# A change to a kernel

A Trainium2 kernel in raw Bass. Each change is traced through the code before it is run; then its result is given, and at the end why.

## The inputs

The reference program's inputs, by name, type and shape:

~~~text
x: float32 [128, 32, 512]
cond_128: float32 [128, 128]
fside_S_0: float32 [32]
L0_cond_weight: float32 [32, 8, 9]
L0_cond_c_weight: float32 [32, 128]
L0_ffn_base_W: float32 [512, 512]
L0_ffn_base_b: float32 [512]
L0_ffn_router_W: float32 [15, 512]
L0_ffn_router_b: float32 [15]
L0_ffn_A: float32 [8, 16, 512]
L0_ffn_B: float32 [8, 512, 16]
L0_ffn_expert_map: int32 [15]
~~~

## The kernel

This version passes the check below. Parts that the changes do not touch are left out, as marked.

~~~python
from contextlib import ExitStack
import concourse.bass as bass
from concourse import mybir
F32 = mybir.dt.float32
BF16 = mybir.dt.bfloat16
F32R = mybir.dt.float32r
I32 = mybir.dt.int32
ALU = mybir.AluOpType
ACT = mybir.ActivationFunctionType
AX_X = mybir.AxisListType.X
P = 128
N, C, L = 128, 32, 512
TAPS, GROUPS, PAD = 9, 4, 4
E, R = 8, 16
ROUTES = 2 * E - 1
TOP = E
LORA_SCALE = 32.0 / 16.0
LOWEST = -3.0e38
CG = C // GROUPS
BP = P // CG
Q = P // CG
TILES = N * C // P
BLK = L // BP
BLKI = BLK + 1
MK = BLK // 2
# ... lines 26 to 32 stand in the diff
FRONT = HR + ROUTES + 1
WIDE = FRONT + L
BANK = 512
HALF = L // 2
XRING = 4
URING = 4
UNROLL = 4
WARM_UP = 6
W_OWN, W_REACH, W_SUM, W_QUARTERS = (1, 2, 4, 7), (0, 3), (9, 10, 5, 8), (11, 6)
W_ALL = 12
COND = N + C + GROUPS + 2 * ROUTES
# ... lines 44 to 46 left out
S_OWN, S_SUM, S_QUARTERS, S_ALL = (0, 1, 5, 8), (2, 3, 6, 9), (4, 7), 10
S_PIECES = ((slice(0, 2), slice(1, 3), (0, 1)), (slice(2, 5), slice(9, 12), (4,)),
            (slice(5, 8), slice(4, 7), (2,)), (slice(8, 10), slice(7, 9), (3,)))
def build(nc, x_first, x_units, x_edges, x_rows, conv_w, wide_w, up_w, base_b, out):
    ctx = ExitStack()
    with ctx:
# ... lines 53 to 61 left out
        conv_hi = sb("conv_hi", [P, S_ALL, P], F32R)
        conv_lo = sb("conv_lo", [P, S_ALL, P], F32R)
        cond_t_sb = cond_in_sb[:, 0:N]
        cond_w_in_sb = cond_in_sb[:, N:N + C].rearrange("p (g o) -> p g o", g=GROUPS)
        conv_b_sb = cond_in_sb[:, N + C:N + C + GROUPS]
        router_b_sb = cond_in_sb[:, N + C + GROUPS:N + C + GROUPS + ROUTES]
        map_sb = cond_in_sb[:, N + C + GROUPS + ROUTES:].bitcast(I32)
        cond_w_sb = sb("cond_w_sb", [P, GROUPS, BP, CG])
        cond_sb = sb("cond_sb", [P, GROUPS, N])
# ... lines 71 to 73 left out
        base_b_sb = sb("base_b_sb", [P, L])
# ... lines 75 to 77 left out
        up_lo = sb("up_lo", [P, L], F32R)
# ... lines 79 to 84 left out
        first_terms = [sb(f"first_terms{i}", [P, 2, Q, MK]) for i in range(START - FIRST)]
        first_edges = sb("first_edges", [P, 2, Q, MK])
        terms = [sb(f"terms{i}", [P, 2, Q, MK]) for i in range(URING)]
        terms_hi = [sb(f"terms_hi{i}", [P, 2, Q, MK], F32R) for i in range(2)]
        terms_lo = [sb(f"terms_lo{i}", [P, 2, Q, MK], F32R) for i in range(2)]
        edges = [sb(f"edges{i}", [P, 2, Q, MK]) for i in range(2)]
        edge_hi = sb("edge_hi", [P, Q, MK], F32R)
        edge_lo = sb("edge_lo", [P, Q, MK], F32R)
# ... lines 93 to 110 left out
        conv_ps = conv_banks[:, :, :].rearrange("p h (j n k) -> p h j n k", j=2, k=MK)
        edge_bank = pb("edge_bank", [P, BANK])
        edge_ps = edge_bank[:, 0:Q * MK].rearrange("p (n k) -> p n k", k=MK)
        odd_bank = pb("odd_bank", [P, BANK])
# ... lines 115 to 117 left out
        cond_ps = edge_bank[:, :].rearrange("p (g n) -> p g n", g=GROUPS)
# ... lines 119 to 121 left out
        wide_in = [sem(f"wide_in{i}") for i in range(RUNS)]
        up_in = sem("up_in")
        base_b_in = sem("base_b_in")
# ... lines 125 to 129 left out
        first_terms_in = [sem(f"first_terms_in{i}") for i in range(START - FIRST)]
        first_edges_in = sem("first_edges_in")
        first_difference = [sem(f"first_difference{i}") for i in range(START - FIRST)]
# ... lines 133 to 138 left out
        up_hi_ready = sem("up_hi_ready")
        up_lo_ready = sem("up_lo_ready")
# ... lines 141 to 146 left out
        xr_loaded = [sem(f"xr_loaded{i}") for i in range(XRING)]
        stored = [sem(f"stored{i}") for i in range(XRING)]
        odd_ready = sem("odd_ready")
        differences_ready = sem("differences_ready")
# ... lines 151 to 154 left out
        edge_lo_ready = sem("edge_lo_ready")
        common_ready = sem("common_ready")
        own_ready = sem("own_ready")
        conv_done = sem("conv_done")
        y_rows_ready = sem("y_rows_ready")
# ... lines 160 to 165 left out
        linear_done = sem("linear_done")
        logits_ready = sem("logits_ready")
        top_ready = sem("top_ready")
# ... lines 169 to 175 left out
        hw_ready = sem("hw_ready")
        hwt_done = sem("hwt_done")
        hw_hi_ready = sem("hw_hi_ready")
        hw_lo_ready = sem("hw_lo_ready")
        out_done = sem("out_done")
        xr_biased = sem("xr_biased")
        out_added = sem("out_added")
# ... lines 183 to 185 left out
        def from_tile(t, least):
            return t >= least
        def up_to_tile(t, most):
            return t <= most
# ... lines 190 to 205 left out
        def _(sync):
            def load_wide(r):
                sync.dma_start(wide_sb[:, r, :], wide_w[:, r, :]).then_inc(wide_in[r], 16)
# ... lines 209 to 224 left out
                    .then_inc(edges_loaded[j], 16)
            for n, rows in enumerate(FIRST_ROWS):
                load_first_x(n, rows)
            load_conv(1)
            load_x(1)
            load_wide(0)
            load_wide(1)
            sync.wait_ge(x_first_in[1], 16)
            load_wide(2)
            load_wide(3)
# ... lines 235 to 251 stand in the diff
            sync.dma_start(xr[1][:, :], x_rows[1]).then_inc(xr_loaded[1], 16)
            load_terms(START + 2, 2)
            load_edges(START // 2 + 1, 1)
# ... lines 255 to 261 stand in the diff
                    i = (k + 1) % XRING
                    if from_tile(t, 3):
                        sync.wait_ge(stored[i], (t - 3 - i) * 4 + 16)
                    sync.dma_start(xr[i][:, :], x_rows[t + 1]).then_inc(xr_loaded[i], 16)
                if up_to_tile(t, TILES - 9):
                    sync.wait_ge(terms_lo_ready, t + 1)
                    load_terms(t + 8, k % URING)
                    if k % 2 == 0:
                        sync.wait_ge(edge_lo_ready, p + 1)
                        load_edges(p + 4, k // 2)
            steps_of(step)
            last = (TILES - 1) % XRING
            sync.wait_ge(out_added, TILES + 1)
# ... lines 275 to 279 left out
        def _(act):
# ... lines 281 to 292 left out
            def conv_high(piece):
# ... lines 294 to 296 left out
                nc.scalar.activation(conv_hi[:, split, :], conv_sb[:, own, :], ACT.Copy)\
                    .then_inc(conv_hi_ready, 1)
            def wide_high(runs):
                for r in runs:
                    act.wait_ge(wide_in[r], 16)
                    nc.scalar.activation(wide_hi[:, r, :], wide_sb[:, r, :], ACT.Copy)\
                        .then_inc(wide_hi_ready, 1)
            def bias_condition(groups, sums):
                act.wait_ge(cond_summed, sums)
# ... lines 306 to 308 left out
            def exponentials(t, k):
                act.wait_ge(top_ready, t + 1)
                nc.scalar.activation(minus_best[k % 2][:, :], top[k % 2][:, 0:1], ACT.Copy,
                                     scale=-1.0).then_inc(best_ready, 1)
                act.wait_ge(best_ready, t + 1)
                nc.scalar.activation(exps[k % 2][:, :], logits[k % 2][:, :], ACT.Exp,
                                     bias=minus_best[k % 2][:, 0:1],
                                     accum_out=total[k % 2][:, :]).then_inc(exps_ready, 1)
            def odd_up(t, i):
                act.wait_ge(terms_loaded[i], (t - START - i) * (16 // URING) + 16)
                if from_tile(t, START + 1):
                    act.wait_ge(differences_ready, t - START)
                nc.scalar.copy(odd_ps, terms[i][:, 1, :, :]).then_inc(odd_ready, 1)
            def terms_high(t, i):
                act.wait_ge(differences_ready, t - START + 1)
                if from_tile(t, START + 2):
                    act.wait_ge(conv_done, t - 1)
                nc.scalar.activation(terms_hi[i % 2][:, :, :, :], terms[i][:, :, :, :], ACT.Copy)\
                    .then_inc(terms_hi_ready, 1)
            def edge_high(p, j):
                act.wait_ge(edge_ready, p - START // 2 + 1)
                if from_tile(p, START // 2 + 1):
                    act.wait_ge(conv_done, p * 2 - 1)
                nc.scalar.activation(edge_hi[:, :, :], edges[j][:, 0, :, :], ACT.Copy)\
                    .then_inc(edge_hi_ready, 1)
            def y_high(t, k, tiles=1):
                act.wait_ge(y_ready, t + 1)
                if from_tile(t, 2):
                    act.wait_ge(linear_done, t - 1)
                nc.scalar.activation(y_hi[k % 2][:, :, :], y[k % 2][:, :, :], ACT.Copy)\
                    .then_inc(y_hi_ready, tiles)
            def hw_high(t, k):
                if from_tile(t, 2):
                    act.wait_ge(out_done, t - 1)
                act.wait_ge(hwt_done, t + 1)
                nc.scalar.activation(hw_hi[k % 2][:, :], hwt_of(t), ACT.Copy)\
                    .then_inc(hw_hi_ready, 1)
            act.wait_ge(cond_in, 16)
            cond_weights(slice(0, 1))
            cond_weights(slice(1, GROUPS))
            bias_condition(range(1), 1)
            conv_high(0)
            wide_high(range(RUNS))
# ... lines 352 to 381 stand in the diff
                        edge_high(p + 2, k // 2)
                if up_to_tile(t, TILES - 6):
                    odd_up(t + 5, (k + 1) % URING)
                if t == 1:
                    conv_high(2)
                    conv_high(3)
            steps_of(step)
            last = (TILES - 1) % XRING
            act.wait_ge(out_added, TILES + 2)
            act.dma_start(out[TILES - 1, :, HALF:], xr[last][:, HALF:]).then_inc(stored[last], 16)
        @block.gpsimd
        def _(pool):
# ... lines 394 to 396 left out
            nc.gpsimd.memset(ident[:, :], 0.0).then_inc(ident_zeroed, 1)
            pool.wait_ge(ident_zeroed, 1)
            nc.gpsimd.affine_select(out=ident[:, :], in_=ident[:, :], compare_op=ALU.not_equal,
                                    fill=1.0, base=0, pattern=[[-1, P]], channel_multiplier=1)\
                .then_inc(ident_ready, 1)
            def conv_low(piece):
                split, own, _ = S_PIECES[piece]
                pool.wait_ge(conv_hi_ready, piece + 1)
                nc.gpsimd.tensor_tensor(conv_lo[:, split, :], conv_sb[:, own, :],
# ... lines 406 to 412 stand in the diff
                pool.wait_ge(terms_hi_ready, t - START + 1)
                nc.gpsimd.tensor_tensor(terms_lo[i % 2][:, :, :, :], terms[i][:, :, :, :],
                                        terms_hi[i % 2][:, :, :, :].bitcast(F32), ALU.subtract)\
                    .then_inc(terms_lo_ready, 1)
            def edge(p, j):
                pool.wait_ge(edges_loaded[j], (p - START // 2 - j) * 8 + 16)
                nc.gpsimd.tensor_tensor(edges[j][:, 0, :, :], edges[j][:, 0, :, :],
                                        edges[j][:, 1, :, :], ALU.subtract).then_inc(edge_ready, 1)
            def edge_low(p, j):
                pool.wait_ge(edge_hi_ready, p - START // 2 + 1)
                nc.gpsimd.tensor_tensor(edge_lo[:, :, :], edges[j][:, 0, :, :],
                                        edge_hi[:, :, :].bitcast(F32), ALU.subtract)\
                    .then_inc(edge_lo_ready, 1)
# ... lines 426 to 430 left out
            def up_low():
                pool.wait_ge(up_scaled_ready, 1)
                pool.wait_ge(up_hi_ready, 1)
                nc.gpsimd.tensor_tensor(up_lo[:, :], up_scaled[:, :], up_hi[:, :].bitcast(F32),
                                        ALU.subtract).then_inc(up_lo_ready, 1)
# ... lines 436 to 438 left out
            nc.gpsimd.tensor_tensor(first_terms[0][:, 0, :, :], first_terms[0][:, 0, :, :],
                                    first_terms[0][:, 1, :, :], ALU.subtract)\
                .then_inc(first_difference[0], 1)
            pool.wait_ge(first_edges_in, 16)
            nc.gpsimd.tensor_tensor(first_edges[:, 0, :, :], first_edges[:, 0, :, :],
                                    first_edges[:, 1, :, :], ALU.subtract)\
                .then_inc(first_edge_ready, 1)
            conv_low(1)
            y_low(1, 1, 2)
# ... lines 448 to 471 stand in the diff
                    if k % 2 == 0:
# ... lines 473 to 478 stand in the diff
            def keep_warm(bank, count):
                for n in range(count):
                    nc.tensor.matmul(bank.rearrange("p (a n) -> p a n", n=P), zeros[:, :],
                                     zeros[:, :].unsqueeze(1).to_broadcast([P, BANK // P, P]),
                                     start=True, stop=True)
            def conv_first(t):
                own, reach = t % 2, 1 - t % 2
                nc.tensor.matmul(first_ps[:, t % 2, :, :], conv_sb[:, W_OWN[t], :],
                                 x_in[t][:, :, own:own + BLK], start=True, stop=False)
# ... lines 488 to 510 stand in the diff
            def linear(t, k, runs, banks=(FRONT_BANK, NEXT_BANK),
                       products=(HIGH, W_REST, Y_REST), last=(RUNS - 1, Y_REST)):
                for r in runs:
                    for product in products:
                        a, w = product
                        for b in banks:
                            columns = (0, FRONT + HALF) if b == FRONT_BANK else (FRONT + HALF, WIDE)
                            mm = nc.tensor.matmul(
                                sums_of(t, k)[:, b, 0:columns[1] - columns[0]], a[k % 2][:, r, :],
                                w[:, r, columns[0]:columns[1]],
                                start=r == 0 and product is HIGH,
                                stop=r == last[0] and product is last[1])
                return mm
            def cond_sums(groups, copies):
                pe.wait_ge(cond_w_ready, copies)
                if groups.start == 1:
                    pe.wait_ge(cond_biased, groups.start)
                if groups.start == 0:
                    pe.wait_ge(cond_in, 16)
                for g in groups:
                    mm = nc.tensor.matmul(cond_ps[:, g, :],
                                          cond_w_sb[:, g, :, :].rearrange("p r o -> p (r o)"),
                                          cond_t_sb[:, :], start=True, stop=True)
                mm.then_inc(cond_summed, 1)
# ... lines 535 to 540 stand in the diff
                    pe.wait_ge(ident_ready, 1)
                pe.wait_ge(hw_ready, t + 1)
                nc.tensor.transpose(hwt_of(t), hw[k % 2][:, :], ident[:, :])\
# ... lines 544 to 553 stand in the diff
                            first = FRONT if b == FRONT_BANK else 0
                            mm = nc.tensor.matmul(
                                sums_of(t, k)[:, b, first:first + HALF], a[k % 2][:, :],
                                w[:, b * HALF:(b + 1) * HALF], start=False, stop=True,
                                skip_group_check=True)
                    mm.then_inc(out_done, 1)
            pe.wait_ge(zeros_ready, 1)
            keep_warm(wide_ps[1][:, 1, :], WARM_UP)
            pe.wait_ge(conv_w_in[0], 16)
            for n, rows in enumerate(FIRST_ROWS):
                pe.wait_ge(x_first_in[n], 16)
                for j, block in ((W_OWN[0], 0), (W_REACH[0], 1)):
                    if n == 1 and block == 1:
                        cond_sums(range(1), 1)
                    mm = nc.tensor.matmul(first_ps[:, 0, rows, :], conv_sb[:, j, :],
                                          x_in[0][:, rows, block:block + BLK],
                                          start=j == W_OWN[0], stop=j == W_REACH[0])
            mm.then_inc(conv_done, 1)
# ... lines 572 to 574 left out
            cond_sums(range(1, GROUPS - 1), 2)
            def conv_whole(t):
                i, h = t - FIRST, t % 2
                pe.wait_ge(y_rows_ready, t - 1)
                pe.wait_ge(conv_w_in[2 + i], 16)
                pe.wait_ge(first_terms_in[i], 16)
                nc.tensor.matmul(conv_ps[:, h, 0, :, :], conv_sb[:, W_SUM[t], :],
                                 first_terms[i][:, 1, :, :], start=True, stop=True)
                pe.wait_ge(first_difference[i], 1)
                mm = nc.tensor.matmul(conv_ps[:, h, 1, :, :], conv_sb[:, W_OWN[t], :],
                                      first_terms[i][:, 0, :, :], start=True, stop=True)
                if h == 0:
                    pe.wait_ge(cond_biased, GROUPS)
                    pe.wait_ge(first_edge_ready, 1)
                    mm = nc.tensor.matmul(edge_ps, conv_sb[:, W_QUARTERS[t // 2], :],
                                          first_edges[:, 0, :, :], start=True, stop=True)
                mm.then_inc(conv_done, 1)
            def first_step():
                runs = range(RUNS)
                def high(r):
                    pe.wait_ge(wide_hi_ready, r + 1)
                    linear(0, 0, (r,), products=(HIGH,))
                def y_rest(r):
                    linear(0, 0, (r,), products=(Y_REST,))
                def w_rest(r):
                    pe.wait_ge(wide_lo_ready, r + 1)
                    linear(0, 0, (r,), products=(W_REST,))
                pe.wait_ge(y_hi_first, 1)
                high(0)
                cond_sums(range(GROUPS - 1, GROUPS), 2)
                high(1)
# ... lines 606 to 617 stand in the diff
                    linear(0, 0, runs[RUNS - 1:], (bank,), (W_REST,), (RUNS - 1, W_REST))\
                        .then_inc(done, 1)
                conv_whole(2)
            def second_step():
                runs = range(RUNS)
# ... lines 623 to 635 stand in the diff
                    pe.wait_ge(y_rows_ready, TILES)
                    linear(t, k, range(RUNS), (FRONT_BANK,)).then_inc(front_done, 1)
                    turn_hw(t - 1, k - 1)
                    linear(t, k, range(2), (NEXT_BANK,))
                    pe.wait_ge(y_lo_ready, t + 2)
                    pe.wait_ge(out_added, t - 1)
                    linear(t + 1, k + 1, range(RUNS), (FRONT_BANK,)).then_inc(front_done, 1)
                    up(t - 1, k - 1)
                    linear(t, k, range(2, RUNS), (NEXT_BANK,)).then_inc(linear_done, 1)
                elif t == TILES - 1:
                    turn_hw(t - 1, k - 1)
                    linear(t, k, range(3), (NEXT_BANK,))
                    turn_hw(t, k)
                    linear(t, k, range(3, RUNS), (NEXT_BANK,)).then_inc(linear_done, 1)
                    up(t - 1, k - 1, ((FRONT_BANK,), (NEXT_BANK,)))
                else:
                    up(t - 1, k - 1, ((FRONT_BANK,), (NEXT_BANK,)))
            def step(t, k, p, q):
                runs = range(RUNS)
                if t >= TILES - 2:
                    return last_steps(t, k)
                if t == 0:
                    first_step()
                elif t == 1:
                    second_step()
                else:
                    pe.wait_ge(out_added, t - 1)
                    pe.wait_ge(y_hi_ready, t + 1)
                    linear(t, k, runs, (FRONT_BANK,), (HIGH,))
                    linear(t, k, runs, (FRONT_BANK,), (W_REST,))
                    pe.wait_ge(y_lo_ready, t + 1)
# ... lines 667 to 681 stand in the diff
                    .then_inc(out_added, 1)
            def condition_first(t):
                dve.wait_ge(conv_done, t + 1)
                c = cond_sb[:, t, 0:Q]
                nc.vector.tensor_tensor(
                    y_rows[t % 2][:, :, :, :],
                    first_ps[:, t % 2, :, :].rearrange("p n (k a) -> p n a k", a=2),
                    c.unsqueeze(2).unsqueeze(3).to_broadcast([P, Q, 2, MK]), ALU.add)\
                    .then_inc(y_rows_ready, 1)
            def condition(t, g, q):
                h = g % 2
                shared, other = 1 - h, h
                rows = y_rows[h]
                dve.wait_ge(conv_done, t + 1)
                c = cond_sb[:, g, bass.ds(q * Q, Q)]
                nc.vector.tensor_tensor(rows[:, :, shared, :], conv_ps[:, h, 0, :, :],
                                        c.unsqueeze(2).to_broadcast([P, Q, MK]), ALU.add)\
                    .then_inc(common_ready, 1)
                dve.wait_ge(common_ready, t - FIRST + 1)
                nc.vector.tensor_tensor(rows[:, :, other, :], conv_ps[:, h, 1, :, :],
                                        rows[:, :, shared, :], ALU.add).then_inc(own_ready, 1)
            def reach(t, g):
                h = g % 2
                shared = 1 - h
                rows = y_rows[h]
                reached = slice(EDGE, P) if h == 0 else slice(0, EDGE)
                dve.wait_ge(own_ready, t - FIRST + 1)
                nc.vector.tensor_tensor(rows[reached, :, shared, :], edge_ps[reached],
                                        rows[reached, :, shared, :], ALU.add)\
                    .then_inc(y_rows_ready, 1)
            def difference(t, i):
                dve.wait_ge(odd_ready, t - START + 1)
                nc.vector.tensor_tensor(terms[i][:, 0, :, :], terms[i][:, 0, :, :], odd_ps,
                                        ALU.subtract).then_inc(differences_ready, 1)
            def choose(t, k):
                i = k % 2
                dve.wait_ge(front_done, t + 1)
                nc.vector.tensor_tensor(logits[i][:, :], sums_of(t, k)[:, 0, HR:HR + ROUTES],
                                        router_b_sb[:, :], ALU.add).then_inc(logits_ready, 1)
            def best(t, k):
                i = k % 2
                nc.vector.max(top[i][:, :], logits[i][:, :]).then_inc(top_ready, 1)
            def mark(t, k):
                i = k % 2
                nc.vector.match_replace(rest_of(t, k), top[i][:, :], logits[i][:, :], LOWEST)\
                    .then_inc(rest_ready, 1)
            def weigh(t, k):
                i = k % 2
                dve.wait_ge(exps_ready, t + 1)
                dve.wait_ge(rest_ready, t + 1)
                nc.vector.scalar_tensor_tensor(out=weight_of(t, k), in0=rest_of(t, k),
                                               scalar=LOWEST, in1=exps[i][:, :],
                                               op0=ALU.is_equal, op1=ALU.mult)\
                    .then_inc(weight_ready, 1)
                nc.vector.reciprocal(inv[i][:, :], total[i][:, :]).then_inc(inv_ready, 1)
                dve.wait_ge(weight_ready, t + 1)
                nc.vector.tensor_tensor(spread[i][:, :, :], is_expert[:, :, :],
                                        weight_of(t, k).unsqueeze(1).to_broadcast([P, E, ROUTES]),
                                        ALU.mult).then_inc(spread_ready, 1)
                dve.wait_ge(spread_ready, t + 1)
                nc.vector.tensor_reduce(expert_w[i][:, :], spread[i][:, :, :], AX_X, ALU.add)\
                    .then_inc(expert_w_ready, 1)
                if from_tile(t, 2):
                    dve.wait_ge(hwt_done, t - 1)
                dve.wait_ge(inv_ready, t + 1)
                dve.wait_ge(expert_w_ready, t + 1)
                nc.vector.scalar_tensor_tensor(
                    out=hw[i][:, :].rearrange("p (e r) -> p e r", e=E),
                    in0=sums_of(t, k)[:, 0, 0:HR].rearrange("p (e r) -> p e r", e=E),
                    scalar=inv[i][:, 0:1],
                    in1=expert_w[i][:, :].unsqueeze(2).to_broadcast([P, E, R]),
                    op0=ALU.mult, op1=ALU.mult).then_inc(hw_ready, 1)
            def turn(t, k):
                dve.wait_ge(y_rows_ready, t + 1)
                if from_tile(t, 3):
                    dve.wait_ge(y_lo_ready, t - 1)
                nc.vector.transpose(
                    y[k % 2][:, :, :].rearrange("p r (n o) -> p n r o", n=Q),
                    y_rows[k % 2][:, :, :, :].rearrange("p n a k -> p n (a k)"))\
                    .then_inc(y_ready, 1)
            def hw_low(t, k):
                dve.wait_ge(hw_hi_ready, t + 1)
                if from_tile(t, 2):
                    dve.wait_ge(out_done, t - 1)
                nc.vector.tensor_tensor(hw_lo[k % 2][:, :], hwt_of(t),
                                        hw_hi[k % 2][:, :].bitcast(F32), ALU.subtract)\
                    .then_inc(hw_lo_ready, 1)
# ... lines 769 to 786 left out
            turn(0, 0)
# ... lines 788 to 792 left out
            dve.wait_ge(cond_biased, 2)
            condition_first(1)
            turn(1, 1)
            choose(0, 0)
            dve.wait_ge(logits_ready, 1)
            best(0, 0)
            dve.wait_ge(top_ready, 1)
            mark(0, 0)
            dve.wait_ge(first_terms_in[1], 16)
# ... lines 802 to 822 stand in the diff
                    dve.wait_ge(top_ready, 2)
# ... lines 824 to 836 stand in the diff
                    choose(t, k)
                    dve.wait_ge(logits_ready, t + 1)
                    best(t, k)
                    dve.wait_ge(top_ready, t + 1)
                    mark(t, k)
                    weigh(t, k)
                    hw_low(t - 1, k - 1)
                    add_out(t - 2, (k - 2) % UNROLL)
                    return
                if t == TILES:
                    hw_low(t - 1, k - 1)
# ... lines 848 to 866 stand in the diff
            for t in range(TILES - 2, TILES):
                for b in range(2):
                    half = xr[t % XRING][:, b * HALF:(b + 1) * HALF]
                    dve.wait_ge(out_done, TILES - 1 + (t - TILES + 2) * 2 + b)
                    nc.vector.tensor_tensor(half, linear_sums(t, t % UNROLL)[:, b, :], half,
                                            ALU.add).then_inc(out_added, 1)
def kernel(x, cond_128, fside_S_0, L0_cond_weight, L0_cond_c_weight, L0_ffn_base_W, L0_ffn_base_b,
           L0_ffn_router_W, L0_ffn_router_b, L0_ffn_A, L0_ffn_B, L0_ffn_expert_map):
    import numpy as np
    from concourse import bacc
    from concourse.bass_utils import run_bass_kernel_spmd
    x = np.asarray(x)
    quads = np.pad(x, ((0, 0), (0, 0), (PAD + BP // 2, 2 * BP)))
    quads = quads.reshape(N // Q, Q, GROUPS, CG, -1).transpose(0, 2, 1, 3, 4)
    blocks = []
    for g in range(GROUPS):
        first = (1 - g % 2) * BP // 2
        own = quads[:, g, :, :, first:first + BLKI * BP].reshape(N // Q, Q, CG, BLKI, BP)
        blocks.append(own.transpose(0, 4, 2, 1, 3).reshape(N // Q, P, Q, BLKI))
    blocks = np.stack(blocks, axis=1)
    units, edges = [], []
    for g in range(0, GROUPS, 2):
        even, odd = blocks[:, g], blocks[:, g + 1]
        units += [np.stack([even[..., 0:BLK:2], even[..., 1:BLK:2]], axis=2),
                  np.stack([odd[..., 2:BLKI:2], odd[..., 1:BLKI:2]], axis=2)]
        edges.append(np.stack([
            np.concatenate([even[:, :EDGE, :, 2:BLKI:2], odd[:, EDGE:, :, 0:BLK:2]], axis=1),
            np.concatenate([even[:, :EDGE, :, 1:BLK:2], odd[:, EDGE:, :, 1:BLKI:2]], axis=1)],
            axis=2))
    units = np.stack(units[:GROUPS], axis=1).reshape(TILES, P, 2, Q, MK)
    edges = np.stack(edges, axis=1).reshape(TILES // 2, P, 2, Q, MK)
    w = np.asarray(L0_cond_weight)
    conv = np.zeros((W_ALL, BP, CG, BP, CG), w.dtype)
    for g in range(GROUPS):
        own_w = w[g * CG:(g + 1) * CG].transpose(2, 1, 0)
        later = g % 2 * BP // 2
        for s in range(BP):
            for r in range(BP):
                tap = s - r + later
                if 0 <= tap < TAPS:
                    conv[W_OWN[g], s, :, r] = conv[W_SUM[g], s, :, r] = own_w[tap]
                tap += BP if g % 2 == 0 else -BP
                if 0 <= tap < TAPS:
                    for i in W_REACH[g:g + 1] + (W_SUM[g], W_QUARTERS[g // 2]):
                        conv[i, s, :, r] = own_w[tap]
    def by_position(a):
        a = np.asarray(a).reshape(-1, MK, 2, BP // 4, RUNS)
        return a.transpose(3, 2, 1, 4, 0).reshape(P, RUNS, -1)
    columns = [by_position(L0_ffn_A), by_position(L0_ffn_router_W), by_position(L0_ffn_base_W)]
    columns[1] = np.pad(columns[1], ((0, 0), (0, 0), (0, FRONT - HR - ROUTES)))
    given = {
        "x_first": blocks[0, 0:FIRST],
        "x_units": units[FIRST:],
        "x_edges": edges[FIRST // 2:],
        "x_rows": x.reshape(N // Q, Q, GROUPS, CG, L).transpose(0, 2, 1, 3, 4).reshape(TILES, P, L),
        "conv_w": np.concatenate([np.asarray(cond_128).T, np.asarray(L0_cond_c_weight).T,
                                  np.tile(np.asarray(fside_S_0).reshape(GROUPS, CG).T, (BP, 1)),
                                  np.tile(np.asarray(L0_ffn_router_b), (P, 1)),
                                  np.tile(np.asarray(L0_ffn_expert_map).view(np.float32), (P, 1)),
                                  conv.reshape(W_ALL, P, P).transpose(1, 0, 2).reshape(P, -1)],
# ... lines 927 to 933 stand in the diff
    for name, a in given.items():
        a = np.ascontiguousarray(a)
        arrays[name] = a
        args.append(nc.dram_tensor(name, a.shape, mybir.dt.from_np(a.dtype),
                                   kind="ExternalInput").ap())
    out = nc.dram_tensor("out", (TILES, P, L), F32, kind="ExternalOutput").ap()
    build(nc, *args, out)
    r = run_bass_kernel_spmd(nc, [arrays], core_ids=[0])
    rows = r.results[0]["out"].reshape(N // Q, GROUPS, Q, CG, L)
    return rows.transpose(0, 2, 1, 3, 4).reshape(N, C, L)
~~~

## The check

Each version is built for the chip and then run in the instruction-level simulator with its race detector on. The run must end, and the outputs must be finite and agree with the reference within bounds. A version can fail by a data race, a semaphore race, a deadlock, NaN or inf, wrong values, a read of memory that it has not written, or a refusal by the build. The simulator fills memory that was never written with NaN and refuses most reads of bytes that still belong to an earlier tile.

## Change 1, to the kernel above

~~~diff
--- before.py
+++ after.py
@@ -26,7 +26,7 @@
 EDGE = P // 2
 START = 4
 FIRST = 2
-LATE = 12
+POST = 4
 FIRST_ROWS = (slice(0, Q // 2), slice(Q // 2, Q))
 RUNS = BP // 4
 HR = E * R
@@ -235,17 +235,17 @@
             sync.wait_ge(x_loaded[1], 16)
             load_conv(2)
             load_first_terms(0)
-            sync.wait_ge(wide_in[0], 16)
+            sync.wait_ge(wide_in[1], 16)
             sync.dma_start(first_edges[:, :, :, :], x_edges[0]).then_inc(first_edges_in, 16)
             load_conv(4)
-            sync.wait_ge(wide_in[1], 16)
+            sync.wait_ge(wide_in[2], 16)
             load_conv(3)
             load_first_terms(1)
-            sync.wait_ge(wide_in[2], 16)
+            sync.wait_ge(wide_in[3], 16)
             load_terms(START, 0)
             load_edges(START // 2, 0)
             sync.dma_start(up_sb[:, :], up_w).then_inc(up_in, 16)
-            sync.dma_start(base_b_sb[:, :], base_b.partition_broadcast(P)).then_inc(base_b_in, 16)
+            sync.dma_start(base_b_sb[:, :], base_b).then_inc(base_b_in, 16)
             sync.dma_start(xr[0][:, :], x_rows[0]).then_inc(xr_loaded[0], 16)
             load_terms(START + 1, 1)
             sync.wait_ge(first_terms_in[1], 16)
@@ -255,7 +255,10 @@
             load_terms(START + 3, 3)
             def step(t, k, p, q):
                 if from_tile(t, 2):
-                    sync.wait_ge(out_added, t - 1 if t < TILES else t)
+                    if up_to_tile(t, POST + 1):
+                        sync.wait_ge(xr_biased, t - 1)
+                    else:
+                        sync.wait_ge(out_added, t - 1 if t < TILES else t)
                     sync.dma_start(out[t - 2], xr[(k - 2) % XRING][:, :])\
                         .then_inc(stored[(k - 2) % XRING], 16)
                 if from_tile(t, 1) and up_to_tile(t, TILES - 2):
@@ -352,30 +355,32 @@
             bias_condition(range(1, GROUPS), 3)
             conv_high(1)
             y_high(1, 1, 2)
+            exponentials(0, 0)
             odd_up(START, 0)
-            exponentials(0, 0)
-            terms_high(START, 0)
             act.wait_ge(up_in, 16)
             nc.scalar.activation(up_hi[:, :], up_sb[:, :], ACT.Copy, scale=LORA_SCALE)\
                 .then_inc(up_hi_ready, 1)
             nc.scalar.activation(up_scaled[:, :], up_sb[:, :], ACT.Copy, scale=LORA_SCALE)\
                 .then_inc(up_scaled_ready, 1)
+            terms_high(START, 0)
             edge_high(START // 2, 0)
             def step(t, k, p, q):
                 if t == 0:
                     return
-                if from_tile(t, LATE) and up_to_tile(t, TILES - 2):
+                if from_tile(t, TILES - 3) and up_to_tile(t, TILES - 2):
                     y_high(t + 1, k + 1)
                 if t == TILES - 1:
                     exponentials(t, k)
                 hw_high(t - 1, k - 1)
-                if not from_tile(t, LATE):
+                if t == 1:
+                    act.wait_ge(hw_lo_ready, 1)
+                    odd_up(START + 1, 1)
+                if t == 1 or from_tile(t, START) and up_to_tile(t, TILES - 4):
                     y_high(t + 1, k + 1)
                 if up_to_tile(t, TILES - 2):
                     exponentials(t, k)
-                if t == 1:
-                    act.wait_ge(hw_lo_ready, 1)
-                    odd_up(START + 1, 1)
+                if t == 2 or t == 3:
+                    y_high(t + 1, k + 1)
                 if up_to_tile(t, TILES - 5):
                     terms_high(t + 4, k)
                     if k % 2 == 0:
@@ -406,7 +411,10 @@
                                         conv_hi[:, split, :].bitcast(F32), ALU.subtract)\
                     .then_inc(conv_lo_ready, 1)
             def bias_rows(t, k):
-                pool.wait_ge(xr_loaded[k], (t - k) * 4 + 16)
+                if from_tile(t, POST):
+                    pool.wait_ge(xr_loaded[k], (t - k) * 4 + 16)
+                else:
+                    pool.wait_ge(out_added, t + 1)
                 nc.gpsimd.tensor_tensor(xr[k][:, :], xr[k][:, :], base_b_sb[:, :], ALU.add)\
                     .then_inc(xr_biased, 1)
             def terms_low(t, i):
@@ -448,24 +456,28 @@
             edge(START // 2, 0)
             def step(t, k, p, q):
                 if t == 0:
+                    up_low()
                     terms_low(t + 4, k)
-                    up_low()
-                    pool.wait_ge(base_b_in, 16)
-                    bias_rows(t, k)
                     edge_low(p + 2, k // 2)
                     y_low(t + 2, k + 2)
+                    pool.wait_ge(base_b_in, 16)
+                    bias_rows(0, 0)
                     return
                 if t == 1:
-                    bias_rows(t, k)
                     terms_low(t + 4, k)
                     edge(p + 3, 1 - k // 2)
                     y_low(t + 2, k + 2)
+                    return
+                if t == 2:
+                    terms_low(t + 4, k)
                     conv_low(2)
+                    edge_low(p + 2, k // 2)
                     conv_low(3)
+                    bias_rows(1, 1)
                     return
-                if from_tile(t, 3) and up_to_tile(t, TILES - 2):
+                if up_to_tile(t, TILES - 2):
                     y_low(t + 1, k + 1)
-                if up_to_tile(t, TILES - 1):
+                if from_tile(t, START + 1) and up_to_tile(t, TILES - 1):
                     bias_rows(t, k)
                 if up_to_tile(t, TILES - 5):
                     terms_low(t + 4, k)
@@ -473,6 +485,11 @@
                         edge_low(p + 2, k // 2)
                     elif up_to_tile(t, TILES - 7):
                         edge(p + 3, 1 - k // 2)
+                if t == 3:
+                    bias_rows(2, 2)
+                if t == 4:
+                    bias_rows(3, 3)
+                    bias_rows(4, 0)
             steps_of(step)
         @block.tensor
         def _(pe):
@@ -488,23 +505,28 @@
                 nc.tensor.matmul(first_ps[:, t % 2, :, :], conv_sb[:, W_REACH[t], :],
                                  x_in[t][:, :, reach:reach + BLK], start=False, stop=True)\
                     .then_inc(conv_done, 1)
-            def conv(t, g, p):
+            def products(sums, j, hi, lo):
+                for w, a in ((conv_hi, hi), (conv_lo, hi), (conv_hi, lo)):
+                    mm = nc.tensor.matmul(sums, w[:, j, :], a[:, :, :],
+                                          start=w is conv_hi and a is hi, stop=a is lo)
+                return mm
+            def conv_blocks(t, g):
                 h = g % 2
                 pe.wait_ge(terms_lo_ready, t - START + 1)
-                parts = [(conv_ps[:, h, 0, :, :], S_SUM[g], terms_hi[h][:, 1], terms_lo[h][:, 1]),
-                         (conv_ps[:, h, 1, :, :], S_OWN[g], terms_hi[h][:, 0], terms_lo[h][:, 0])]
                 pe.wait_ge(y_rows_ready, t - 1)
-                if h == 0:
-                    parts.append((edge_ps, S_QUARTERS[g // 2], edge_hi, edge_lo))
                 if t < 2 * START and h == 0:
                     pe.wait_ge(conv_lo_ready, 2 + g // 2 * 2)
-                for n, (sums, j, hi, lo) in enumerate(parts):
-                    if n == 2:
-                        pe.wait_ge(y_rows_ready, t)
-                        pe.wait_ge(edge_lo_ready, p - START // 2 + 1)
-                    for w, a in ((conv_hi, hi), (conv_lo, hi), (conv_hi, lo)):
-                        mm = nc.tensor.matmul(sums, w[:, j, :], a[:, :, :],
-                                              start=w is conv_hi and a is hi, stop=a is lo)
+                products(conv_ps[:, h, 0, :, :], S_SUM[g], terms_hi[h][:, 1], terms_lo[h][:, 1])
+                return products(conv_ps[:, h, 1, :, :], S_OWN[g], terms_hi[h][:, 0],
+                                terms_lo[h][:, 0])
+            def conv_edges(t, g, p):
+                pe.wait_ge(y_rows_ready, t)
+                pe.wait_ge(edge_lo_ready, p - START // 2 + 1)
+                return products(edge_ps, S_QUARTERS[g // 2], edge_hi, edge_lo)
+            def conv(t, g, p):
+                mm = conv_blocks(t, g)
+                if g % 2 == 0:
+                    mm = conv_edges(t, g, p)
                 mm.then_inc(conv_done, 1)
             FRONT_BANK, NEXT_BANK = 0, 1
             HIGH, W_REST, Y_REST = (y_hi, wide_hi), (y_hi, wide_lo), (y_lo, wide_hi)
@@ -535,6 +557,7 @@
             def turn_hw(t, k):
                 if not from_tile(t, 1):
                     pe.wait_ge(odd_ready, 1)
+                    pe.wait_ge(differences_ready, 1)
                 elif up_to_tile(t, TILES - START - 2):
                     pe.wait_ge(odd_ready, t + 2)
                 if not from_tile(t, 1):
@@ -544,10 +567,12 @@
                     .then_inc(hwt_done, 1)
             def up(t, k, groups=((FRONT_BANK, NEXT_BANK),)):
                 if not from_tile(t, 1):
-                    pe.wait_ge(up_lo_ready, 1)
+                    pe.wait_ge(up_hi_ready, 1)
                 pe.wait_ge(hw_hi_ready, t + 1)
                 for n, group in enumerate(groups):
                     for a, w in ((hw_hi, up_hi), (hw_hi, up_lo), (hw_lo, up_hi)):
+                        if w is up_lo and not from_tile(t, 1):
+                            pe.wait_ge(up_lo_ready, 1)
                         if a is hw_lo and n == 0:
                             pe.wait_ge(hw_lo_ready, t + 1)
                         for b in group:
@@ -606,12 +631,12 @@
                 pe.wait_ge(y_lo_first, 1)
                 y_rest(0)
                 y_rest(1)
+                w_rest(0)
                 high(2)
                 y_rest(2)
-                w_rest(0)
+                w_rest(1)
                 high(3)
                 linear(0, 0, (3,), products=(Y_REST,), last=(RUNS - 1, W_REST))
-                w_rest(1)
                 w_rest(2)
                 pe.wait_ge(wide_lo_ready, RUNS)
                 for bank, done in ((FRONT_BANK, front_done), (NEXT_BANK, linear_done)):
@@ -623,13 +648,14 @@
                 pe.wait_ge(y_hi_ready, 2)
                 linear(1, 1, runs, (FRONT_BANK,), (HIGH,))
                 linear(1, 1, runs, (FRONT_BANK,), (W_REST,))
+                conv_whole(3)
                 pe.wait_ge(y_lo_ready, 2)
                 linear(1, 1, runs, (FRONT_BANK,), (Y_REST,)).then_inc(front_done, 1)
-                conv_whole(3)
                 turn_hw(0, 0)
-                linear(1, 1, runs[:3], (NEXT_BANK,))
+                linear(1, 1, runs[:2], (NEXT_BANK,))
                 up(0, 0)
-                linear(1, 1, runs[3:], (NEXT_BANK,)).then_inc(linear_done, 1)
+                linear(1, 1, runs[2:], (NEXT_BANK,)).then_inc(linear_done, 1)
+                conv_blocks(START, 0)
             def last_steps(t, k):
                 if t == TILES - 2:
                     pe.wait_ge(y_lo_ready, t + 1)
@@ -667,15 +693,20 @@
                     linear(t, k, runs, (FRONT_BANK,), (Y_REST,)).then_inc(front_done, 1)
                     turn_hw(t - 1, k - 1)
                     linear(t, k, runs[:2], (NEXT_BANK,))
+                    if t == 2:
+                        conv_edges(START, 0, START // 2).then_inc(conv_done, 1)
                     up(t - 1, k - 1)
                     linear(t, k, runs[2:], (NEXT_BANK,)).then_inc(linear_done, 1)
-                if from_tile(t, 1) and up_to_tile(t, TILES - 4):
+                if from_tile(t, 2) and up_to_tile(t, TILES - 4):
                     conv(t + 3, (k + 3) % GROUPS, p + 2)
             steps_of(step)
         @block.vector
         def _(dve):
             def add_out(t, k):
-                dve.wait_ge(xr_biased, t + 1)
+                if from_tile(t, POST):
+                    dve.wait_ge(xr_biased, t + 1)
+                else:
+                    dve.wait_ge(xr_loaded[k], 16)
                 dve.wait_ge(out_done, t + 1)
                 rows = xr[k][:, :].rearrange("p (b n) -> p b n", b=2)
                 nc.vector.tensor_tensor(rows, linear_sums(t, k), rows, ALU.add)\
@@ -802,21 +833,19 @@
             nc.vector.tensor_tensor(first_terms[1][:, 0, :, :], first_terms[1][:, 0, :, :],
                                     first_terms[1][:, 1, :, :], ALU.subtract)\
                 .then_inc(first_difference[1], 1)
-            difference(START, 0)
             dve.wait_ge(is_expert_ready, 1)
             weigh(0, 0)
+            difference(START, 0)
             dve.wait_ge(cond_biased, GROUPS)
             def step(t, k, p, q):
                 if t == 0:
                     condition(2, 2, 0)
+                    hw_low(0, 0)
                     reach(2, 2)
                     turn(2, 2)
-                    hw_low(0, 0)
                     choose(1, 1)
                     dve.wait_ge(logits_ready, 2)
                     best(1, 1)
-                    condition(3, 3, 0)
-                    reach(3, 3)
                     return
                 if t == 1:
                     add_out(0, 0)
@@ -824,13 +853,40 @@
                     mark(1, 1)
                     difference(START + 1, 1)
                     weigh(1, 1)
+                    condition(3, 3, 0)
+                    reach(3, 3)
+                    return
+                if t == 2:
+                    hw_low(1, 1)
+                    choose(2, 2)
+                    dve.wait_ge(logits_ready, 3)
+                    best(2, 2)
                     turn(3, 3)
+                    add_out(1, 1)
+                    dve.wait_ge(top_ready, 3)
+                    mark(2, 2)
+                    difference(START + 2, 2)
+                    weigh(2, 2)
+                    condition(4, 0, 1)
+                    reach(4, 0)
+                    return
+                if t == 3:
+                    condition(5, 1, 1)
+                    hw_low(2, 2)
+                    choose(3, 3)
+                    dve.wait_ge(logits_ready, 4)
+                    best(3, 3)
+                    turn(4, 0)
+                    reach(5, 1)
+                    add_out(2, 2)
+                    dve.wait_ge(top_ready, 4)
+                    mark(3, 3)
+                    difference(START + 3, 3)
+                    weigh(3, 3)
+                    turn(5, 1)
                     return
                 if up_to_tile(t, TILES - 3):
                     condition(t + 2, (k + 2) % GROUPS, q + (k + 2) // GROUPS)
-                    if from_tile(t, LATE):
-                        reach(t + 2, (k + 2) % GROUPS)
-                        turn(t + 2, k + 2)
                 if up_to_tile(t, TILES - 2):
                     hw_low(t - 1, k - 1)
                 if t == TILES - 1:
@@ -848,19 +904,19 @@
                     return
                 choose(t, k)
                 dve.wait_ge(logits_ready, t + 1)
-                if from_tile(t, LATE) and up_to_tile(t, TILES - 5):
-                    difference(t + 4, k)
                 best(t, k)
-                if not from_tile(t, LATE):
+                if up_to_tile(t, TILES - 3):
                     reach(t + 2, (k + 2) % GROUPS)
+                    if from_tile(t, TILES - 4):
+                        turn(t + 2, k + 2)
                 dve.wait_ge(top_ready, t + 1)
                 if up_to_tile(t, TILES - 3):
                     add_out(t - 1, (k - 1) % UNROLL)
                 mark(t, k)
-                if not from_tile(t, LATE):
+                if up_to_tile(t, TILES - 5):
                     difference(t + 4, k)
                 weigh(t, k)
-                if not from_tile(t, LATE):
+                if up_to_tile(t, TILES - 5):
                     turn(t + 2, k + 2)
             steps_of(step)
             dve.wait_ge(xr_biased, TILES)
@@ -927,7 +983,7 @@
                                  axis=1),
         "wide_w": np.concatenate(columns, axis=2),
         "up_w": np.asarray(L0_ffn_B).transpose(0, 2, 1).reshape(E * R, L),
-        "base_b": np.asarray(L0_ffn_base_b),
+        "base_b": np.tile(np.asarray(L0_ffn_base_b), (P, 1)),
     }
     nc = bacc.Bacc("TRN2", target_bir_lowering=False, num_devices=1)
     arrays, args = {}, []
~~~

### Trace

1. The diff, in order.
- `LATE = 12` becomes `POST = 4`.
- sync preamble: three `wide_in` waits move by one index. `base_b_sb` loads a plain [P, L] array.
- sync step: stores of tiles 0..3 wait on `xr_biased` instead of `out_added`.
- scalar: `exponentials(0, 0)` precedes `odd_up(START, 0)`, `terms_high` follows the up copies, and `y_high` and `odd_up(START + 1, 1)` move.
- gpsimd: `bias_rows` for tiles 0..3 waits on `out_added`. Steps 0..4 are reordered.
- tensor: `conv` splits into `conv_blocks`/`conv_edges` (conv banks, `edge_bank`). `turn_hw` gains `differences_ready`, and `up` waits later on `up_lo_ready`. The first two steps are reordered.
- vector: `add_out` waits on `xr_loaded` for tiles 0..3. Steps 0..3 are written out, and `reach`, `turn` and `difference` move in the rest.
- host: `base_b` is tiled to (P, L).

2. Host and sync. `np.tile(..., (P, 1))` gives 128 x 512, the shape of `base_b_sb`. All four `load_wide` calls stand before the changed waits, so `wide_in[1..3]` reach 16. Every printed use of `LATE` is gone.

3. Who orders the xr slots? Tile 0: `dve.wait_ge(xr_loaded[k], 16)`, then the add gives `out_added` 1. Pool waits for `out_added` 1, adds the bias and gives `xr_biased` 1. Sync step 2 waits `xr_biased` 1, then stores. At sync step 5 the wait is 4, tile 3's bias. At step 6 it is `out_added` 5, tile 4, whose add waited `xr_biased` 5. The reload of xr[0] with tile 4 at sync step 3 waits `stored[0]` 16, and `bias_rows(4, 0)` waits `xr_loaded[0]` (4-0)*4+16 = 32. Pool bias order is 0 (step 0), 1 (step 2), 2 (step 3), 3 and 4 (step 4), then 5..31: 32 increments, matching `dve.wait_ge(xr_biased, TILES)`. `base_b_in` is waited before the first.

4. Can pool's new waits close a cycle? Step 0 needs `terms_hi_ready` 1, `edge_hi_ready` 1, `y_hi` of tile 2 (scalar step 1) and `out_added` 1 (vector step 1). Vector step 1 needs `out_done` 1 from `up(0, 0)`, which needs `up_lo_ready` 1, now pool's first act of step 0. Scalar's `y_high(2, 2)` needs `turn(2, 2)` in vector step 0 and `linear_done` 1. Nothing there waits on bias 0. The body of `y_low` is left out.

5. The odd bank. Vector now runs `weigh(0, 0)` before `difference(START, 0)`, so `hw_ready` 1 no longer implies that the read of `odd_ps` ended. The Trainium skill's PSUM page makes a tensor write against a vector read of one bank and quadrant an error. Does the transpose race it? `pe.wait_ge(differences_ready, 1)` was added in `turn_hw` for tile 0, and that settles the case. For later tiles `difference(t+4)` precedes `weigh(t)` in vector order: step 1 has 5 then weigh 1, step 2 has 6 then weigh 2, and the generic step the same. `odd_up(5)` waits `hw_lo_ready` 1. `odd_up(6)` waits `differences_ready` 2, and `turn_hw(1)` waits `odd_ready` 3. `odd_up(7)` waits `differences_ready` 3, behind `hw_low(1, 1)`.

6. First tensor steps. `first_step` only permutes products: start stays on run 0 HIGH and the last W_REST of run 3 stops. Step 1: `conv_whole(3)` waits `y_rows_ready` 2 (bank 1 read by `condition_first(1)`) and `first_difference[1]`, both in vector's preamble. Then `front_done` 2 and `turn_hw(0, 0)`; scalar gives `hw_hi_ready` 1, and vector step 0 runs `condition(2)` (conv_done 3), `hw_low(0)`, `reach(2)`. `up(0)` proceeds.

7. `conv_blocks(START, 0)` ends tensor step 1: `terms_lo_ready` 1, `y_rows_ready` 3, `conv_lo_ready` 2. Splits 0 and 2 lie in pieces 0 and 1. Bank 0's last reader is `condition(2)`, before `reach(2)`. It signals nothing; `conv_edges(START, 0, 2)` in step 2 gives `conv_done` 5. It waits `y_rows_ready` 4, which is `reach(3)`, the last reader of the edge bank, at the end of vector step 1. That end needs `exps_ready` 2 and `odd_ready` 2 (both scalar step 1), and `conv_done` 4. All are earlier than tensor step 2's edges.

8. Are terms_hi[0] or edge_hi overwritten between the halves? `terms_high(6)` waits `conv_done` 5 and `edge_high(3)` waits `conv_done` 3*2-1 = 5, both after the edges. terms_lo and edge_lo follow through those semaphores. `conv(5)` follows with `conv_done` 6 and needs `terms_lo_ready` 2 (pool step 1).

9. Step 2 across engines. Tensor: `out_added` 1, `y_hi_ready` 3, `y_lo_ready` 3 (pool step 0), `front_done` 3, `turn_hw(1)`, edges, `up(1)`. Vector: `hw_low(1)`, `choose(2)`, `best`, `turn(3)`, `add_out(1)` at `out_done` 2, `difference(6)` at `odd_ready` 3, `weigh(2)` at `exps_ready` 3, `condition(4)` at `conv_done` 5. Scalar: `hw_high(1)`, `exponentials(2)`, `y_high(3)` at `y_ready` 4, `terms_high(6)`. No loop appears.

10. Step 3. `condition(5)` waits `conv_done` 6. y_rows[1] was read by `turn(3)`, before it. `turn(4, 0)` waits `y_rows_ready` 5 and `y_lo_ready` 3. `reach(5)` gives 6, which `conv_edges(6)` awaits after `front_done` 4. `conv_lo_ready` 4 comes from pool step 2, whose `bias_rows(1, 1)` stands after it. Scalar's `y_high(4)` follows `exponentials(3)`; `y_ready` 5 comes after `best(3)`, so these agree. `turn(5, 1)` waits `y_lo_ready` 4.

11. Middle, t = 12. `condition(14)` waits `conv_done` 15 (tensor step 11). `reach(14)` follows `best`, and `turn(14)` is last. Scalar step 13 runs `hw_high(12)`, then `y_high(14)`, for which `y_ready` 15 is already on its way. y_rows[0] was turned for tile 12 in step 10, before `condition(14)` writes it.

12. Tail. t = 27: `turn(29)` last, `difference(31)` the final one. t = 28: `turn(30)` after `reach(30)`. t = 29: scalar runs `y_high(30)` first (`y_ready` 31 from vector 28, `linear_done` 29 from tensor 28), then `hw_high(28)`. Vector turns 31 before `add_out(28)`. t = 30: `y_high(31)` has `y_ready` 32 and `linear_done` 30. Tensor's `out_added` 29 comes from vector step 29.

13. Operands and names. `products(...)` slices [P, Q, MK] views with three indices, which is legal. `linear` shadows the name only by its own parameter. `start` and `stop` fall on the first and third products. The second group in a conv bank clears the bits after the first group is complete, harmless by the skill's PSUM page. How `steps_of` walks the tiles is left out.

14. Weighing. No fault was found on the printed lines. The riskiest new access is the tile 0 transpose into the odd bank beside `difference(START, 0)`, closed by `pe.wait_ge(differences_ready, 1)`. Next is the split convolution, closed by `conv_done` 5 coming only from the edges. The forecast is that the version passes, with the remaining doubt in the unseen lines.

Verdict before the run: it passes the check (chance of passing: 86 in 100).

### Result

The version passed the check. It also gave the right result on a Trainium2 chip.

## Why change 1 passed

A near version failed with a data race:

~~~text
PsumBankConflict: PSUM bank conflict (core 0): PE WRITE(odd_bank) and the earlier DVE READ(odd_bank) both use PSUM bank 3, partitions 0-31, and nothing orders them: the earlier instruction is DVE instruction #21 and engine PE is only synchronized with DVE instructions through #20.
Prior Instruction I-2715 : DVE TensorTensor wait:S[odd_ready]>=1 out=[dt.float32@terms0_set:[[512, 128], [1, 256]]] in=[dt.float32@terms0_set:[[512, 128], [1, 256]], dt.float32@odd_bank_set:[[512, 128], [1, 256]]] op=AluOpType.subtract  update:S[differences_ready]++1
[cut]
~~~

From that version to this one:

~~~diff
--- before.py
+++ after.py
@@ -558,4 +558,5 @@
                 if not from_tile(t, 1):
                     pe.wait_ge(odd_ready, 1)
+                    pe.wait_ge(differences_ready, 1)
                 elif up_to_tile(t, TILES - START - 2):
                     pe.wait_ge(odd_ready, t + 2)
~~~

The easiest place to break is `odd_bank`. Scalar copies the tile 4 odd terms into `odd_ps` there, Vector reads them in `difference(START, 0)`, and the near version's message shows a PE write to the same bank.

In the kernel before the change, `difference(START, 0)` stood ahead of `weigh(0, 0)`. Waiting for `hw_ready` 1, which `weigh` raises last, therefore also covered the read. The change puts `weigh(0, 0)` first, so `hw_ready` 1 can arrive before the read is done, and `odd_ready` 1 only says that Scalar has written.

The near version lacks `pe.wait_ge(differences_ready, 1)`. Its message names DVE #21, a subtract from `odd_bank` that waits for `odd_ready` and raises `differences_ready`: this is `difference(START, 0)`. PE is synchronized only through #20, likely the `hw` product. The PE write is likely the transpose in `turn_hw(0, 0)`. The added wait covers exactly #21.

The rule is in the message (same bank, same partitions, nothing orders them). The Trainium skill's page on PSUM agrees: a TensorE write beside a VectorE read in one bank and quadrant is a collision, which raises an error and can return wrong data. This version ran right on the chip; no chip run of the near version is shown.

The trace in hindsight. Step 5 decided it: it saw that `hw_ready` 1 no longer covers the read of `odd_ps` and closed the case with `pe.wait_ge(differences_ready, 1)`. Its later counts hold too: `turn_hw(1)` waits for `odd_ready` 3, and `odd_up(7)` for `differences_ready` 3. Step 5 took the bank of `hwt_of` from left-out lines; the near version's message supports it. Steps 4 and 9 rested partly on the unseen body of `y_low`, and step 13 names `steps_of` as left out. The pass settles, for this build and run, the doubts about a cycle through pool's new waits and about the convolution split around `conv_done` 5.

To carry over. When a reorder moves a PSUM read behind the instruction whose semaphore releases another engine's write to that bank, check that the writer still waits for the read, for example on a semaphore raised by the read itself or by a later compute instruction of the same engine.
